# A change to a kernel

A Trainium2 kernel in raw Bass. Each change is traced through the code before it is run; then its result is given, and at the end why.

## The inputs

From the reference program:

~~~python
kernel_name = 'mk_flamingo_gated_d2_seqx_r4_b06db5'
~~~

The reference program's inputs, by name, type and shape:

~~~text
x: float32 [16, 128, 256]
ctx_1024: float32 [16, 128, 256]
g_xattn: float32 [2]
g_ffn: float32 [2]
L0_xattn_W_Q: float32 [256, 1024]
L0_xattn_W_K: float32 [256, 1024]
L0_xattn_W_V: float32 [256, 1024]
L0_xattn_W_O: float32 [1024, 256]
L0_ffn_gate_w: float32 [32, 256]
L0_ffn_gate_up_w: float32 [32, 256, 256]
L0_ffn_down_w: float32 [32, 256, 128]
L1_xattn_Wq: float32 [256, 256]
L1_xattn_bq: float32 [256]
L1_xattn_Wk: float32 [256, 256]
L1_xattn_bk: float32 [256]
L1_xattn_Wv: float32 [256, 256]
L1_xattn_bv: float32 [256]
L1_ffn_router_w: float32 [4, 256]
L1_ffn_rn_g: float32 [256]
L1_ffn_rn_b: float32 [256]
L1_ffn_w1: float32 [4, 256, 512]
L1_ffn_ln_g: float32 [4, 512]
L1_ffn_ln_b: float32 [4, 512]
L1_ffn_w2: float32 [4, 512, 256]
L1_ffn_on_g: float32 [256]
L1_ffn_on_b: float32 [256]
~~~

## The kernel

This version passes the check below. Parts that the changes do not touch are left out, as marked.

~~~python
from contextlib import ExitStack
import concourse.bass as bass
from concourse import mybir
F32 = mybir.dt.float32
F32R = mybir.dt.float32r
ALU = mybir.AluOpType
ACT = mybir.ActivationFunctionType
AX_X = mybir.AxisListType.X
P = 128
D = 256
KC = D // P
TOK = 2048
TILES = TOK // P
GT = 4
GW = GT * P
GROUPS = TILES // GT
HEADS, DH = 16, 64
HD = HEADS * DH
CH = HD // P
EXPERTS, TOPK, XD = 32, 8, 128
EG = 4
EGS = EXPERTS // EG
E1, H1 = 4, 512
HC1 = H1 // P
# ... lines 25 to 27 left out
def product(pe, out, stationary, moving, chunks, start=True, stop=True, skip=False):
    last = None
    for k in range(chunks):
        for n, (a, b) in enumerate(PASSES):
            last = pe.matmul(out, stationary(a, k), moving(b, k), start=start and k == 0 and n == 0,
                             stop=stop and k == chunks - 1 and n == 2, skip_group_check=skip)
    return last
class Space:
# ... lines 36 to 43 left out
    def sems(self, *names):
        return [self.stack.enter_context(self.nc.semaphore(f"{self.prefix}_{n}")) for n in names]
# ... lines 46 to 57 left out
A_WEIGHTS = {"wq": (KC, HD), "wk": (KC, HD), "wv": (KC, HD), "wo": (CH, D)}
A_WORK = {"v32": (GT, HD), "p32": (GT, 2, P), "vs32": (GT, 2, DH), "neg": (2, GT), "sums": (GT, 2), "rinv": (GT, 2), "unused": (2536,), "xn32": (GT, D)}
def stage_a(nc, dram, keep, region):
    x, xnT, ctxT, ident, tg = keep
    with ExitStack() as stack:
        sp_ = Space(nc, stack, "a")
        w = {n: sp_.pair(n, [P, *s]) for n, s in A_WEIGHTS.items()}
        raw, work = carve(region, A_WEIGHTS), carve(region, A_WORK)
# ... lines 66 to 75 left out
        stats = sp_.sb("stats", [P, GT, 6])
        mv = sp_.sb("mv", [P, GT, 2])
        ve = sp_.sb("ve", [P, GT])
        rstd = sp_.sb("rstd", [P, GT])
        neghalf = sp_.sb("neghalf", [P, GT])
        pad = sp_.sb("pad", [P, 4])
        neg, sums, rinv = (work[n] for n in ("neg", "sums", "rinv"))
# ... lines 83 to 86 left out
        g_in, ctx_in, wq_in, wk_in, wv_in, wo_in = sp_.sems("g_in", "ctx_in", "wq_in", "wk_in", "wv_in", "wo_in")
        x_in = sp_.sems(*[f"x_in{g}" for g in range(GROUPS)])
        split_hi, split_lo, split_v, ident_done = sp_.sems("split_hi", "split_lo", "split_v", "ident_done")
        job_done, act_hi, ring_done = sp_.sems("job_done", "act_hi", "ring_done")
        s_done, neg_done, exp_done, rinv_done, vs32_done = sp_.sems("s_done", "neg_done", "exp_done", "rinv_done", "vs32_done")
        vhi_done, vlo_done, phi_done, plo_done, pv_done = sp_.sems("vhi_done", "vlo_done", "phi_done", "plo_done", "pv_done")
        ohi_done, ot_done, o_done, x_upd, staged = sp_.sems("ohi_done", "ot_done", "o_done", "x_upd", "staged")
        st_done, mv_done, ve_done, rstd_done, xn_ready, held = sp_.sems("st_done", "mv_done", "ve_done", "rstd_done", "xn_ready", "held")
        JOBS0, HIS0 = 10, 6
        jobs, his = {}, {}
# ... lines 97 to 110 left out
        def _(sp):
            sp.dma_start(x[:, 0:GT, :], dram["x"][:, 0:GT, :]).then_inc(x_in[0], 16)
            sp.dma_start(ctx_raw[:, :, :], dram["ctxT"]).then_inc(ctx_in, 16)
            sp.dma_start(raw["wv"][:, :, :], dram["wv"]).then_inc(wv_in, 16)
            for g in range(1, GROUPS):
                sp.dma_start(x[:, GT * g:GT * g + GT, :], dram["x"][:, GT * g:GT * g + GT, :]).then_inc(x_in[g], 16)
        @block.gpsimd
        def _(pool):
            pool.memset(ident[:, :], 0.0).then_inc(ident_done, 1)
            pool.memset(neghalf[:, :], -0.5).then_inc(ident_done, 1)
# ... lines 121 to 123 left out
            def rsqrt(n):
                pool.wait_ge(ve_done, n + 1)
                pool.tensor_tensor(rstd[:, :], ve[:, :], neghalf[:, :], ALU.pow).then_inc(rstd_done, 1)
# ... lines 127 to 160 left out
        def _(act):
# ... lines 162 to 165 left out
            for name, sem in zip(SPLITS, (wq_in, ctx_in, wk_in)):
                act.wait_ge(sem, 16)
                hi, src = (ctxT[0], ctx_raw) if name == "ctx" else (w[name][0], raw[name])
                act.activation(hi[:, :, :], src[:, :, :], ACT.Copy).then_inc(split_hi, 1)
            act.wait_ge(g_in, 16)
            act.activation(tg[:, :], graw[:, :], ACT.Tanh).then_inc(g_in, 1)
            def ln_hi(job, kc, g):
                act.wait_ge(job_done, job + 1)
                act.activation(xnT[0][:, kc, bass.ds(g * GW, GW)], ring[kc][:, :], ACT.Copy).then_inc(act_hi, 1)
            def qk_hi(which, job, bank, buf, n):
                act.wait_ge(job_done, job + 1)
                if n is not None:
                    act.wait_ge(s_done, n)
                dst, scale = (qT, DH ** -0.5) if which == "q" else (kT, 1.0)
                act.activation(dst[buf][0][:, :], ring[bank][:, :], ACT.Copy, scale=scale).then_inc(act_hi, 1)
            def exps(n, part, first):
# ... lines 182 to 186 left out
                for b in range(2 * part, 2 * part + 2):
                    for j in range(2):
                        ins = act.activation(p32[:, b, j, :], psS[:, j, b, :], ACT.Exp, bias=neg[:, j, b:b + 1],
                                             accum_out=sums[:, b, j:j + 1])
                if part == 1:
                    ins.then_inc(exp_done, 1)
# ... lines 193 to 220 left out
        def _(dve):
# ... lines 222 to 225 left out
            def ln_stats(n, g, landed):
# ... lines 227 to 231 left out
                for t in range(GT):
                    dve.bn_stats(stats[:, t, :], x[:, gx * GT + t, :]).then_inc(st_done, 1)
# ... lines 234 to 236 left out
                for t in range(GT):
                    dve.bn_aggr(mv[:, t, :], stats[:, t, :]).then_inc(mv_done, 1)
                dve.wait_ge(mv_done, GT * n + GT)
                dve.tensor_scalar(ve[:, :], mv[:, :, 1], EPS_LN, None, ALU.add).then_inc(ve_done, 1)
            def ln_apply(n, gx):
                dve.wait_ge(rstd_done, n + 1)
                for t in range(GT):
                    dve.tensor_scalar(xn32[:, t, :], x[:, gx * GT + t, :], mv[:, t, 0:1], rstd[:, t:t + 1],
                                      ALU.subtract, ALU.mult).then_inc(xn_ready, 1)
# ... lines 246 to 250 left out
            def v_out(job, bank, t, half):
                dve.wait_ge(job_done, job + 1)
                dve.tensor_copy(v32[:, t, half * 512:half * 512 + 512], ring[bank][:, :]).then_inc(ring_done, 1)
            def qk_lo(which, hi, bank, buf):
                dve.wait_ge(act_hi, hi + 1)
                if which == "q":
                    dve.scalar_tensor_tensor(qT[buf][1][:, :], ring[bank][:, :], DH ** -0.5,
                                             qT[buf][0][:, :].bitcast(F32), ALU.mult, ALU.subtract).then_inc(ring_done, 1)
# ... lines 259 to 261 left out
            def minus_max(n):
                dve.wait_ge(s_done, n + 1)
                dve.tensor_reduce(neg[:, :, :], psS[:, :, :, :], AX_X, ALU.max, negate=True).then_inc(neg_done, 1)
            def scale_values(n, c, rows, first):
                dve.wait_ge(exp_done, n + 1)
                dve.reciprocal(rinv[:, :, :], sums[:, :, :]).then_inc(rinv_done, 1)
                dve.wait_ge(rinv_done, n + 1)
                dve.wait_ge(ring_done, rows)
                dve.tensor_tensor(vs32[:, :, :, :], v32[:, :, c * P:c * P + P].rearrange("p t (j d) -> p t j d", j=2),
                                  rinv[:, :, :].unsqueeze(3).broadcast_to([P, GT, 2, DH]), ALU.mult).then_inc(vs32_done, 1)
# ... lines 272 to 279 left out
            def out_lo(n):
                dve.wait_ge(ohi_done, 2 * n + 2)
                for j in range(2):
                    lanes = slice(DH * j, DH * j + DH)
                    ins = dve.tensor_tensor(oT[1][lanes, :, :], psV[lanes, :, P * j:P * j + P],
                                            oT[0][lanes, :, :].bitcast(F32), ALU.subtract)
                ins.then_inc(ot_done, 1)
# ... lines 287 to 311 left out
            with dve.Fori(0, GROUPS) as i:
# ... lines 313 to 331 left out
                dve.scalar_tensor_tensor(x[:, at, :], psO[:, :, :], tg[:, 0:1], x[:, at, :],
                                         ALU.mult, ALU.add).then_inc(x_upd, 1)
# ... lines 334 to 339 left out
        def _(pe):
            def ring_free(job, first=False):
                if not first:
                    pe.wait_ge(ring_done, job - 1)
# ... lines 344 to 354 left out
            def qk_job(which, job, bank, c, g):
                ring_free(job)
                src = xnT if which == "q" else ctxT
                wt = w["w" + which]
                product(pe, ring[bank][:, :], lambda a, k: wt[a][:, k, c * P:c * P + P],
                        lambda b, k: src[b][:, k, bass.ds(g * GW, GW)], KC).then_inc(job_done, 1)
# ... lines 361 to 417 left out
def stage_b(nc, dram, keep, region):
    x, xnT, ctxT, ident, tg = keep
    ITEMS = EG * GROUPS
    UP = KC * 2 * XD
    with ExitStack() as stack:
        sp_ = Space(nc, stack, "b")
# ... lines 424 to 427 left out
        neg = sp_.sb("neg", [P, TILES])
# ... lines 429 to 448 left out
        g_in, g_split, lg_done, r_done, ex_done, cT_ps, cT_done, cw_out, padded = sp_.sems(
            "g_in", "g_split", "lg_done", "r_done", "ex_done", "cT_ps", "cT_done", "cw_out", "padded")
        w_in, w_split, share_in0, share_in1, later_in = sp_.sems("w_in", "w_split", "share_in0", "share_in1", "later_in")
        share_in = [share_in0, share_in1]
        g_done, u_done, d_done, s_done, t_done, h_done, hhi_done, hlo_done, acc_done, yT_done, x_upd = sp_.sems(
# ... lines 454 to 462 left out
        def _(sp):
            def load_weights(eg):
                sp.dma_start(wraw[:, :], dram["moe"][eg, :, :]).then_inc(w_in, 16)
            def load_share(eg, tg_):
                rows = dram["shares"][bass.ds(eg * EG, EG), tg_ * GW:tg_ * GW + GW]
                sp.dma_start(share[tg_ % 2][:, :, :], rows.partition_broadcast(P)).then_inc(share_in[tg_ % 2], 16)
            load_weights(0)
            for n in LATER:
                sp.dma_start(later[n], dram[n]).then_inc(later_in, 16)
            sp.wait_ge(w_split, 2)
            load_weights(1)
            sp.wait_ge(cT_done, 1)
# ... lines 475 to 477 left out
            sp.wait_ge(cw_out, 16 * GT)
            load_share(0, 0)
            load_share(0, 1)
            with sp.Fori(0, EGS) as eg:
                for t in range(GROUPS):
                    sp.wait_ge(t_done, ITEMS * eg + EG * (t + 1))
                    load_share((eg + (t + 2) // GROUPS) % EGS, (t + 2) % GROUPS)
                    if t == 1:
                        sp.wait_ge(w_split, 2 * eg + 4)
                        load_weights((eg + 2) % EGS)
            sp.wait_ge(later_in, 16 * len(LATER))
            sp.wait_ge(w_in, 16 * (EGS + 2))
            sp.wait_ge(share_in[0], 16 * (2 * EGS + 1))
            sp.wait_ge(share_in[1], 16 * (2 * EGS + 1))
        @block.gpsimd
        def _(pool):
# ... lines 494 to 502 left out
            with pool.Fori(0, EGS // 2 - 1) as p:
                for q in range(2):
# ... lines 505 to 508 left out
                    pool.tensor_tensor(pad[:, 1:2], pad[:, 1:2], pad[:, 1:2], ALU.add).then_inc(padded, 1)
# ... lines 510 to 513 left out
        def _(act):
# ... lines 515 to 528 left out
        def _(dve):
# ... lines 530 to 539 left out
            def chain(ins):
                steps[0] += 1
                ins.then_inc(r_done, 1)
                dve.wait_ge(r_done, steps[0])
            def wide(a, n=EXPERTS):
# ... lines 545 to 547 left out
            dve.tensor_tensor(lg[:, :, :], logits, wide(neg[:, :]), ALU.add).then_inc(ex_done, 1)
            dve.wait_ge(ex_done, 2)
            for t in range(TILES):
                last = dve.max(top[:, t, :], ex[:, t, :])
            chain(last)
            for t in range(TILES):
                last = dve.match_replace(rest[:, t, :], top[:, t, :], ex[:, t, :], -1.0)
# ... lines 555 to 561 left out
            def add_up(t, buf):
                at = slice(t * GW, t * GW + GW)
                dve.tensor_tensor(acc[:, :, at], acc[:, :, at], psY[buf][:, :, :], ALU.add).then_inc(acc_done, 1)
            with dve.Fori(0, EGS // 2) as p:
                for k in range(2 * ITEMS):
# ... lines 567 to 571 left out
                    dve.tensor_tensor(weighted[:, :], silu[b][:, :], share[t % 2][:, e, :], ALU.mult).then_inc(t_done, 1)
                    dve.wait_ge(t_done, m + 1)
                    dve.wait_ge(u_done, m + 1)
                    dve.tensor_tensor(h32[b][:, :], weighted[:, :], psU[b][:, :], ALU.mult).then_inc(h_done, 1)
# ... lines 576 to 585 left out
            for g in range(GROUPS):
                dve.wait_ge(yT_done, g + 1)
                at = slice(g * GT, g * GT + GT)
                dve.scalar_tensor_tensor(x[:, at, :], psY[g % 2][:, :, :].rearrange("p k (t d) -> p (k t) d", d=D),
                                         tg[:, 2:3], x[:, at, :], ALU.mult, ALU.add).then_inc(x_upd, 1)
        @block.tensor
        def _(pe):
# ... lines 593 to 626 left out
            for g in range(GROUPS):
# ... lines 628 to 630 left out
                for t in range(GT):
                    for c in range(KC):
                        at = t * D + c * P
                        mm = pe.transpose(psY[g % 2][:, at // GW, at % GW:at % GW + P],
                                          acc[:, c, (g * GT + t) * P:(g * GT + t) * P + P], ident[:, :])
                mm.then_inc(yT_done, 1)
# ... lines 637 to 647 stand in the diff
    COUNTED = {"job": "KVNQSTUMRLt", "out": "KVNQTMRL", "t": "t", "hi": "KVNQTMR", "lo": "KVQR", "S": "S", "U": "U"}
    def __init__(self, jobs, before):
        self.jobs, self.before = jobs, before
    def count(self, what, name):
# ... lines 652 to 662 left out
def turns(i):
    def number(what, jobs):
        return sum(n[0] in Turns.COUNTED[what] for n in jobs)
    if i is None:
        return Turns(FIRST_JOBS, {w: 0 for w in Turns.COUNTED})
    before = {w: number(w, LOOP_JOBS) * i + number(w, FIRST_JOBS) for w in Turns.COUNTED}
# ... lines 669 to 675 stand in the diff
        wt = {n: sp_.pair(n, [P, *s]) for n, s in C_WEIGHTS.items()}
        router = sp_.pair("router", [P, KC, E1])
        router_raw = sp_.sb("router_raw", [P, KC, E1])
        xn32, p32, z32, oacc, out32 = (work[n] for n in ("xn32", "p32", "z32", "oacc", "out32"))
        f32, a32 = ([work[f"{n}_{b}"] for b in range(2)] for n in ("f32", "a32"))
# ... lines 681 to 685 left out
        v = sp_.pair("v", [P, GT, D])
        stage = sp_.sb("stage", [P, GT, 2, KC, P], F32R)
        pT = sp_.pair("pT", [P, GT, P])
        a = [sp_.pair(f"a{b}", [P, GW]) for b in range(2)]
        vec = {n: sp_.sb(n, [P, KC]) for n in ("bq", "bk", "rn_g", "rn_b")}
        vec |= {n: work[n] for n in ("ln_g", "ln_b")}
# ... lines 692 to 697 stand in the diff
        hid = [sp_.ps(f"hid{t}", [P, H1]) for t in range(GT)]
        psY = sp_.ps("y", [P, GT, D])
        small = ("router", "bq", "bk", "rn_g", "rn_b")
        w1_in, small_in, wide_in, w1_hi, w1_lo = sp_.sems("w1_in", "small_in", "wide_in", "w1_hi", "w1_lo")
        EARLY = ("aq", "ak", "av", "w2")
        w_hi, w_lo, masks, staged, job_done, act_hi, ring_done, lo_done = sp_.sems(
            "w_hi", "w_lo", "masks", "staged", "job_done", "act_hi", "ring_done", "lo_done")
        held, st_done, mv_done, ve_done, rstd_done, xn_ready = sp_.sems("held", "st_done", "mv_done", "ve_done", "rstd_done", "xn_ready")
        neg_done, exp_done, coef_done, x_c = sp_.sems("neg_done", "exp_done", "coef_done", "x_c")
# ... lines 707 to 713 stand in the diff
            return ring[r.parity(name)]
        block = stack.enter_context(nc.Block())
        @block.sync
        def _(sp):
            sp.dma_start(raw["w1"], dram["w1"]).then_inc(w1_in, 16)
            for n in small:
                dst = router_raw[:, :, :] if n == "router" else vec[n][:, :]
                sp.dma_start(dst, dram[n]).then_inc(small_in, 16)
            sp.wait_ge(w_lo, len(EARLY) + 1)
            for n in wide:
                sp.dma_start(wide[n], dram[n].partition_broadcast(P)).then_inc(wide_in, 16)
# ... lines 725 to 731 stand in the diff
        def _(pool):
            pool.memset(pad[:, 0:1], 0.0).then_inc(out_done, 1)
            pool.wait_ge(w_lo, len(EARLY) + 1)
            pool.memset(below[:, :, :, :], 0.0).then_inc(masks, 1)
            pool.memset(above[:, :, :, :], 0.0).then_inc(masks, 1)
            pool.memset(neghalf, -0.5).then_inc(masks, 1)
            pool.wait_ge(masks, 3)
            for e in range(E1):
                if e:
                    pool.memset(below[:, :, e, 0:e], 1.0).then_inc(masks, 1)
                if e < E1 - 1:
                    pool.memset(above[:, :, e, e + 1:E1], 1.0).then_inc(masks, 1)
            def stage_tiles(g, tiles=range(GT)):
                for t in tiles:
# ... lines 746 to 779 stand in the diff
                act.activation(wt[n][0][:, :, :], raw[n], ACT.Copy).then_inc(w_hi, 1)
            act.wait_ge(small_in, 16 * len(small))
            act.activation(router[0][:, :, :], router_raw[:, :, :], ACT.Copy).then_inc(w_hi, 1)
            act.wait_ge(w_lo, len(EARLY) + 1)
            def hi(r, name, dst):
                if name[0] in "KVQR":
                    act.wait_ge(ring_done, r.count("out", name))
                    src = f32[int(name[1])]
                else:
                    act.wait_ge(job_done, r.count("job", name))
                    src = of_bank(r, name)[:, 0:(2 * P if name[0] == "T" else GW)]
                if name[0] in "VT":
                    src = src.rearrange("p (t n) -> p t n", t=2)
                act.activation(dst, src, ACT.Copy).then_inc(act_hi, 1)
            def pairs(r, *names):
                for name in names:
                    c = int(name[1])
                    two = slice(2 * c, 2 * c + 2)
                    hi(r, name, {"K": kT[0][:, c, :], "N": nT[0][:, c, :], "Q": qT[0][:, c, :], "M": hT[0][:, c, :],
                                 "R": rT[0][:, c, :], "V": v[0][:, two, :], "T": pT[0][:, two, :]}[name[0]])
            def exps(r, n):
                act.wait_ge(neg_done, n + 1)
                for b in range(GT):
                    ins = act.activation(p32[:, b, :], of_bank(r, "S")[:, b * P:b * P + P], ACT.Exp, bias=neg[:, b:b + 1],
                                         accum_out=sums[:, b:b + 1])
                ins.then_inc(exp_done, 1)
            def normalise(n, turned):
                act.wait_ge(mr_done, n + 1)
                if turned is not None:
                    act.wait_ge(job_done, turned)
# ... lines 810 to 815 stand in the diff
                src = of_bank(r, f"t{e}{c}")[:, :]
                act.activation(a32[c % 2], src, ACT.Relu, scale=vec["ln_g"][:, k:k + 1], bias=vec["ln_b"][:, k:k + 1])
                act.activation(a[c % 2][0][:, :], src, ACT.Relu, scale=vec["ln_g"][:, k:k + 1],
                               bias=vec["ln_b"][:, k:k + 1]).then_inc(ahi_done, 1)
            def round_(i, last):
                r = turns(i)
# ... lines 822 to 830 stand in the diff
                relu(r, 0, 3)
                normalise(E1 * i + 1, r.count("job", "t03"))
                relu(r, 1, 0)
                relu(r, 1, 1)
                for _ in go:
                    pairs(r, "N0", "N1", "V0", "Q0")
                relu(r, 1, 2)
                for _ in go:
                    pairs(r, "Q1")
                relu(r, 1, 3)
                normalise(E1 * i + 2, r.count("job", "t13"))
                for _ in go:
                    pairs(r, "V1")
                relu(r, 2, 0)
                relu(r, 2, 1)
                for _ in go:
                    exps(r, i + 1)
                    pairs(r, "T0", "T1")
                relu(r, 2, 2)
                relu(r, 2, 3)
                normalise(E1 * i + 3, r.count("job", "t23"))
                for c in range(HC1):
                    relu(r, 3, c)
# ... lines 854 to 859 stand in the diff
            act.activation(wt["w1"][0][:, :, :], raw["w1"], ACT.Copy).then_inc(w1_hi, 1)
            exps(r, 0)
            pairs(r, "T0", "T1", "M0", "M1")
# ... lines 863 to 867 left out
        def _(dve):
# ... lines 869 to 876 left out
            dve.wait_ge(wide_in, 16 * (len(wide) + 2))
            dve.wait_ge(masks, MASKS)
            held_now = [0]
            def carry(base, sem, value):
                held_now[0] += 1
# ... lines 882 to 888 stand in the diff
                        dve.wait_ge(sem, value)
                    dve.bn_stats(stats[:, t, :], src_t).then_inc(st_done, 1)
                carry(base, st_done, GT * n + GT)
# ... lines 892 to 916 stand in the diff
                    c = int(name[1])
                    src, dst = of_bank(r, name)[:, :], f32[c]
                    if r.jobs is not FIRST_JOBS or name[0] != "K":
                        dve.wait_ge(lo_done, r.count("lo", name) - 1 - k)
                    dve.wait_ge(job_done, r.count("job", name))
                    if name[0] == "V":
                        ins = dve.tensor_tensor(dst.rearrange("p (t n) -> p t n", t=2), src.rearrange("p (t n) -> p t n", t=2),
                                                wide["bv"].unsqueeze(1).broadcast_to([P, 2, D]), ALU.add)
                    elif name[0] == "K":
                        ins = dve.tensor_scalar(dst, src, vec["bk"][:, c:c + 1], None, ALU.add)
                    elif name[0] == "Q":
                        ins = dve.tensor_scalar(dst, src, vec["bq"][:, c:c + 1], D ** -0.5, ALU.add, ALU.mult)
                    else:
                        ins = dve.tensor_scalar(dst, src, vec["rn_g"][:, c:c + 1], vec["rn_b"][:, c:c + 1],
                                                ALU.mult, ALU.add)
                    ins.then_inc(ring_done, 1)
            def lower(r, *names):
                for name in names:
                    c = int(name[1])
                    two = slice(2 * c, 2 * c + 2)
                    dst = {"K": kT, "N": nT, "Q": qT, "M": hT, "R": rT, "V": v, "T": pT}[name[0]]
                    up, low = (d[:, two, :] if name[0] in "VT" else d[:, c, :] for d in dst)
                    dve.wait_ge(act_hi, r.count("hi", name))
                    if name[0] in "KVQR":
                        src, sem = f32[c], lo_done
                    else:
                        src, sem = of_bank(r, name)[:, 0:(2 * P if name[0] == "T" else GW)], ring_done
                    if name[0] in "VT":
                        src = src.rearrange("p (t n) -> p t n", t=2)
                    dve.tensor_tensor(low, src, up.bitcast(F32), ALU.subtract).then_inc(sem, 1)
            def minus_max(r):
                dve.wait_ge(job_done, r.count("job", "S"))
                dve.tensor_reduce(neg[:, :], of_bank(r, "S")[:, :].rearrange("p (t n) -> p t n", t=GT), AX_X, ALU.max,
                                  negate=True).then_inc(neg_done, 1)
            def coefficients(n):
                dve.wait_ge(exp_done, n + 1)
                dve.reciprocal(coef[:, :], sums[:, :]).then_inc(coef_done, 1)
                dve.wait_ge(coef_done, 2 * n + 1)
                dve.tensor_scalar(coef[:, :], coef[:, :], tg[:, 1:2], None, ALU.mult).then_inc(coef_done, 1)
                dve.wait_ge(coef_done, 2 * n + 2)
            def add_attention(r, g, part):
                dve.wait_ge(job_done, r.count("job", f"U{part}"))
                for b in range(2):
                    at = g * GT + 2 * part + b
                    dve.scalar_tensor_tensor(x[:, at, :], of_bank(r, f"U{part}")[:, b * D:b * D + D],
                                             coef[:, 2 * part + b:2 * part + b + 1], x[:, at, :], ALU.mult, ALU.add).then_inc(x_c, 1)
            def gates(r, i):
                steps = [0]
                CHAIN = 15
                def chain(ins):
                    steps[0] += 1
                    ins.then_inc(w4_done, 1)
# ... lines 969 to 972 left out
                dve.wait_ge(job_done, r.count("job", "L"))
                chain(dve.tensor_reduce(s4[:, :], logits, AX_X, ALU.max, negate=True))
                dve.tensor_tensor(g4[:, :, :], logits, over(s4), ALU.add).then_inc(ring_done, 1)
                dve.wait_ge(e4_done, i + 1)
                chain(dve.tensor_reduce(z4[:, :], e4[:, :, :], AX_X, ALU.add))
                chain(dve.reciprocal(s4[:, :], z4[:, :]))
                chain(dve.tensor_tensor(e4[:, :, :], e4[:, :, :], over(s4), ALU.mult))
                mine = e4[:, :, :].unsqueeze(3).broadcast_to([P, GT, E1, E1])
                other = e4[:, :, :].unsqueeze(2).broadcast_to([P, GT, E1, E1])
                chain(dve.tensor_tensor(ge[:, :, :, :], other, mine, ALU.is_ge))
                chain(dve.tensor_tensor(ge[:, :, :, :], ge[:, :, :, :], below[:, :, :, :], ALU.mult))
                chain(dve.tensor_tensor(gt[:, :, :, :], other, mine, ALU.is_gt))
                chain(dve.tensor_tensor(gt[:, :, :, :], gt[:, :, :, :], above[:, :, :, :], ALU.mult))
                chain(dve.tensor_tensor(ge[:, :, :, :], ge[:, :, :, :], gt[:, :, :, :], ALU.add))
                chain(dve.tensor_reduce(rank[:, :, :], ge[:, :, :, :], AX_X, ALU.add))
                chain(dve.scalar_tensor_tensor(w4[:, :, :], rank[:, :, :], 1.5, e4[:, :, :], ALU.is_lt, ALU.mult))
                chain(dve.tensor_reduce(z4[:, :], w4[:, :, :], AX_X, ALU.add))
                chain(dve.tensor_scalar(z4[:, :], z4[:, :], EPS_GATE, None, ALU.add))
                chain(dve.reciprocal(s4[:, :], z4[:, :]))
                chain(dve.tensor_tensor(w4[:, :, :], w4[:, :, :], over(s4), ALU.mult))
                assert steps[0] == CHAIN
            def a_lo(i, e, c):
                dve.wait_ge(ahi_done, HC1 * (E1 * i + e) + c + 1)
                dve.tensor_tensor(a[c % 2][1][:, :], a32[c % 2], a[c % 2][0][:, :].bitcast(F32), ALU.subtract).then_inc(alo_done, 1)
            def add_expert(i, e):
                n = E1 * i + e
# ... lines 999 to 1001 left out
                for t in range(GT):
                    if e == 0:
                        dve.tensor_scalar(oacc[:, t, :], psY[:, t, :], w4[:, t, e:e + 1], None, ALU.mult).then_inc(y_sum, 1)
# ... lines 1005 to 1024 stand in the diff
                go = () if last else (r,)
                held_now[0] = 0
# ... lines 1027 to 1050 stand in the diff
                a_lo(i, 1, 2)
                for _ in go:
                    full(r, "Q1")
                    lower(r, "Q1")
                a_lo(i, 1, 3)
                for _ in go:
                    full(r, "V1")
                    lower(r, "V1")
                add_expert(i, 1)
                a_lo(i, 2, 0)
# ... lines 1061 to 1067 stand in the diff
                a_lo(i, 2, 2)
                for _ in go:
                    add_attention(r, i + 1, 0)
                a_lo(i, 2, 3)
                for _ in go:
                    add_attention(r, i + 1, 1)
# ... lines 1074 to 1096 stand in the diff
            minus_max(r)
            dve.wait_ge(w1_hi, 1)
            dve.tensor_tensor(wt["w1"][1][:, :, :], raw["w1"], wt["w1"][0][:, :, :].bitcast(F32), ALU.subtract).then_inc(w1_lo, 1)
            lower(r, "T0", "T1")
            coefficients(0)
# ... lines 1102 to 1111 stand in the diff
            round_(GROUPS - 1, True)
        @block.tensor
        def _(pe):
            pe.wait_ge(w_lo, len(EARLY) + 1)
# ... lines 1116 to 1121 left out
            def transposed(r, name, src, c):
                bank = turn(r, name)
                for t in range(GT):
                    mm = pe.transpose(bank[:, t * P:t * P + P], src[:, t, c * P:c * P + P], ident[:, :])
                mm.then_inc(job_done, 1)
            def job(r, name, g=None, ready=None):
                kind = name[0]
                if kind in "NMR":
                    pe.wait_ge(xn_ready, ready)
                    transposed(r, name, xn32, int(name[1]))
                    return
                bank = turn(r, name)
                c = int(name[1]) if len(name) > 1 else None
                if kind == "K":
                    mm = product(pe, bank[:, :], lambda p, k: wt["ak"][p][:, k, c * P:c * P + P],
                                 lambda p, k: ctxT[p][:, k, bass.ds(g * GW, GW)], KC)
                elif kind == "Q":
                    pe.wait_ge(ring_done, r.count("out", "N1"))
                    mm = product(pe, bank[:, :], lambda p, k: wt["aq"][p][:, k, c * P:c * P + P],
                                 lambda p, k: nT[p][:, k, :], KC)
                elif kind == "V":
                    for b in range(2):
                        mm = product(pe, bank[:, b * D:b * D + D], lambda p, k: stage[:, 2 * c + b, p, k, :],
                                     lambda p, k: wt["av"][p][:, k, :], KC)
                elif kind == "S":
                    pe.wait_ge(lo_done, r.count("lo", "Q1"))
                    for b in range(GT):
                        at = slice(b * P, b * P + P)
                        mm = product(pe, bank[:, at], lambda p, k: qT[p][:, k, at], lambda p, k: kT[p][:, k, at], KC)
                elif kind == "T":
                    pe.wait_ge(exp_done, r.count("S", "S"))
                    for b in range(2):
                        mm = pe.transpose(bank[:, b * P:b * P + P], p32[:, 2 * c + b, :], ident[:, :])
                elif kind == "U":
                    pe.wait_ge(ring_done, r.count("out", f"T{c}"))
                    if c == 1:
                        pe.wait_ge(lo_done, r.count("lo", "V1"))
                    for b in range(2):
                        mm = product(pe, bank[:, b * D:b * D + D], lambda p, k: pT[p][:, 2 * c + b, :],
                                     lambda p, k: v[p][:, 2 * c + b, :], 1)
                elif kind == "L":
                    pe.wait_ge(lo_done, r.count("lo", "R1"))
                    for t in range(GT):
                        mm = product(pe, bank[:, t * E1:t * E1 + E1], lambda p, k: rT[p][:, k, t * P:t * P + P],
                                     lambda p, k: router[p][:, k, :], KC)
                mm.then_inc(job_done, 1)
            def hidden(e, tiles):
                for t in tiles:
                    product(pe, hid[t][:, :], lambda p, k: hT[p][:, k, t * P:t * P + P],
                            lambda p, k: wt["w1"][p][:, e, k * H1:k * H1 + H1], KC).then_inc(hid_done, 1)
            def second(i, e, c):
                pe.wait_ge(alo_done, HC1 * (E1 * i + e) + c + 1)
                if c == 0 and e:
                    pe.wait_ge(y_sum, GT * (E1 * i + e))
                for t in range(GT):
                    for n, (p, q) in enumerate(PASSES):
                        mm = pe.matmul(psY[:, t, :], a[c % 2][p][:, t * P:t * P + P], wt["w2"][q][:, e, c * D:c * D + D],
                                       start=c == 0 and n == 0 and t % 2 == 0, stop=c == HC1 - 1 and n == 2,
                                       skip_group_check=True)
                if c == HC1 - 1:
                    mm.then_inc(y_done, 1)
            def round_(i, last):
                r = turns(i)
                def jobs(*names, **more):
                    if not last:
                        for name in names:
                            job(r, name, **more)
                def turned(e, c):
                    transposed(r, f"t{e}{c}", z32, c)
# ... lines 1191 to 1204 stand in the diff
                turned(0, 3)
                second(i, 0, 2)
                second(i, 0, 3)
# ... lines 1208 to 1214 stand in the diff
                jobs("V0")
                hidden(2, (2, 3))
                jobs("Q0")
                second(i, 1, 0)
                turned(1, 2)
                jobs("Q1")
# ... lines 1221 to 1224 left out
                jobs("V1")
# ... lines 1226 to 1229 left out
                hidden(3, range(GT))
# ... lines 1231 to 1241 left out
                turned(3, 1)
                second(i, 3, 0)
                turned(3, 2)
# ... lines 1245 to 1251 stand in the diff
                    hidden(0, range(GT))
            r = turns(None)
            for name in ("K0", "K1"):
                job(r, name, g=0)
            job(r, "V0")
            job(r, "V1")
            for name in ("N0", "N1"):
                job(r, name, ready=GT)
            for name in ("Q0", "Q1", "S", "T0", "T1", "U0", "U1"):
                job(r, name)
            for name in ("M0", "M1"):
                job(r, name, ready=2 * GT)
            pe.wait_ge(ring_done, r.count("out", "M1"))
            pe.wait_ge(w1_lo, 1)
            hidden(0, range(GT))
# ... lines 1267 to 1269 left out
def program(nc, dram):
    with ExitStack() as stack:
        keep = Space(nc, stack, "all")
        x = keep.sb("x", [P, TILES, D])
        ctxT = keep.pair("ctxT", [P, KC, TOK])
        ident = keep.sb("ident", [P, P])
        tg = keep.sb("tg", [P, 4])
        region = keep.sb("region", [P, sum(a * b for a, b in C_WEIGHTS.values())])
        with ExitStack() as first:
            xnT = Space(nc, first, "ab").pair("xnT", [P, KC, TOK])
            stage_a(nc, dram, (x, xnT, ctxT, ident, tg), region)
# ... lines 1281 to 1322 left out
~~~

## The check

Each version is built for the chip and then run in the instruction-level simulator with its race detector on. The run must end, and the outputs must be finite and agree with the reference within bounds. A version can fail by a data race, a semaphore race, a deadlock, NaN or inf, wrong values, a read of memory that it has not written, or a refusal by the build. The simulator fills memory that was never written with NaN and refuses most reads of bytes that still belong to an earlier tile. The race detector takes semaphore waits and drains, with what follows from them, as order. Queue order serves between TensorE's matmuls and transposes, except in the row-tile case below; on another engine it does not order a compute instruction's write after an earlier compute instruction's read, whatever the distance. It also counts as data races, when nothing orders them, two engines on one PSUM bank and 32-partition quadrant, reads included; two matmuls from different row tiles of one tiling mode into one bank and quadrant; and two Pool instructions in which different Q7 cores both read or both write the same 16 partitions, the cores being counted from each operand's start partition. A wait on an engine's compute instruction covers its earlier compute instructions. Most reads of SBUF or PSUM bytes last written under another tensor's name are refused, padding included.

## Change 1, to the kernel above

~~~diff
--- before.py
+++ after.py
@@ -637,11 +637,11 @@
 C_WEIGHTS = {"w1": (E1, KC * H1), "w2": (E1, HC1 * D), "aq": (KC, D), "ak": (KC, D), "av": (KC, D)}
 C_WORK = {"z32": (GT, H1), "oacc": (GT, D), "out32": (GT, D), "xn32": (GT, D), "f32_0": (GW,), "f32_1": (GW,), "p32": (GT, P),
           "a32_0": (GW,), "a32_1": (GW,), "bv": (D,), "on_g": (D,), "on_b": (D,), "ln_g": (E1 * HC1,), "ln_b": (E1 * HC1,),
-          "stats": (GT, 6), "mv": (GT, 2), "rstd": (GT,), "ve": (GT,), "neghalf": (GT,), "zs": (GT,), "mr": (GT,), "neg": (GT,), "sums": (GT,), "coef": (GT,),
+          "stats": (GT, 6), "mv": (GT, 2), "rstd": (GT,), "ve": (GT,), "neghalf": (GT,), "mvo": (GT, 2), "veo": (GT,), "os": (GT,), "om": (GT,), "zs": (GT,), "mr": (GT,), "neg": (GT,), "sums": (GT,), "coef": (GT,),
           "g4": (GT, E1), "e4": (GT, E1), "rank": (GT, E1), "w4": (GT, E1), "z4": (GT,), "s4": (GT,),
           "below": (GT, E1, E1), "above": (GT, E1, E1), "ge": (GT, E1, E1), "gt": (GT, E1, E1)}
 FIRST_JOBS = "K0 K1 V0 V1 N0 N1 Q0 Q1 S T0 T1 U0 U1 M0 M1".split()
-LOOP_JOBS = ("K0 K1 R0 R1 t00 t01 L t02 t03  t10 t11 N0 N1 V0 Q0 t12 Q1 t13 V1  "
+LOOP_JOBS = ("K0 K1 t00 t01 R0 R1 L t02 t03  t10 t11 N0 N1 V0 Q0 t12 Q1 t13 V1  "
              "t20 t21 S T0 T1 t22 U0 t23 U1  t30 t31 t32 t33 M0 M1").split()
 LAST_JOBS = [n for n in LOOP_JOBS if n[0] in "tRL"]
 class Turns:
@@ -669,7 +669,7 @@
     return Turns(LAST_JOBS if isinstance(i, int) else LOOP_JOBS, before)
 def stage_cd(nc, dram, keep, region):
     x, _, ctxT, ident, tg = keep
-    LNS0, LNS = 4, 8
+    LNS0, LNS = 3, 8
     with ExitStack() as stack:
         sp_ = Space(nc, stack, "c")
         raw, work = carve(region, C_WEIGHTS), carve(region, C_WORK)
@@ -692,6 +692,7 @@
         wide = {n: work[n] for n in ("bv", "on_g", "on_b")}
         pad = sp_.sb("pad", [P, 4])
         stats, mv, ve, neghalf, rstd, zs, mr, neg, sums, coef = (work[n] for n in ("stats", "mv", "ve", "neghalf", "rstd", "zs", "mr", "neg", "sums", "coef"))
+        mvo, veo, os_, om = (work[n] for n in ("mvo", "veo", "os", "om"))
         g4, e4, rank, w4, z4, s4 = (work[n] for n in ("g4", "e4", "rank", "w4", "z4", "s4"))
         below, above, ge, gt = (work[n] for n in ("below", "above", "ge", "gt"))
         ring = [sp_.ps(f"ring{b}", [P, GW]) for b in range(2)]
@@ -707,7 +708,7 @@
         e4_done, w4_done = sp_.sems("e4_done", "w4_done")
         hid_done, mr_done, z_done, ahi_done, alo_done, y_done, y_sum = sp_.sems(
             "hid_done", "mr_done", "z_done", "ahi_done", "alo_done", "y_done", "y_sum")
-        o_step, out_done = sp_.sems("o_step", "out_done")
+        o_step, out_done, om_done, normed = sp_.sems("o_step", "out_done", "om_done", "normed")
         out_of = {"out": ring_done, "t": ahi_done, "S": exp_done, "U": x_c}
         MASKS = 3 + 2 * (E1 - 1)
         def of_bank(r, name):
@@ -725,7 +726,7 @@
             for n in ("ln_g", "ln_b"):
                 sp.dma_start(vec[n], dram[n]).then_inc(wide_in, 16)
             with sp.Fori(0, GROUPS) as i:
-                sp.wait_ge(o_step, 7 * i + 7)
+                sp.wait_ge(o_step, 3 * i + 5)
                 sp.dma_start(dram["out"].rearrange("(g t) p d -> g p t d", t=GT)[i, :, :, :], out32).then_inc(out_done, 16)
             sp.wait_ge(out_done, 16 * GROUPS + 1)
         @block.gpsimd
@@ -746,34 +747,44 @@
                     for part in range(2):
                         pool.tensor_copy(stage[:, t, part, :, :], ctxT[part][:, :, bass.ds(g * GW + t * P, P)].bitcast(F32)
                                          ).then_inc(staged, 1)
-            def rsqrt(n, dst=rstd):
+            def rsqrt(n, dst=rstd, ve=ve):
                 pool.wait_ge(ve_done, n + 1)
                 pool.tensor_tensor(dst, ve, neghalf, ALU.pow).then_inc(rstd_done, 1)
+            def output(i):
+                pool.wait_ge(normed, i + 1)
+                pool.tensor_tensor(out32, out32, wide["on_g"].unsqueeze(1).broadcast_to([P, GT, D]), ALU.mult).then_inc(o_step, 1)
+                pool.wait_ge(o_step, 3 * i + 3)
+                pool.tensor_tensor(out32, out32, wide["on_b"].unsqueeze(1).broadcast_to([P, GT, D]), ALU.add).then_inc(o_step, 1)
+                pool.wait_ge(o_step, 3 * i + 4)
+                pool.tensor_tensor(out32, out32, x[:, bass.ds(i * GT, GT), :], ALU.add).then_inc(o_step, 1)
             stage_tiles(0)
             rsqrt(0)
             pool.wait_ge(job_done, turns(None).count("job", "V1"))
             stage_tiles(1)
             rsqrt(1)
-            rsqrt(2)
-            rsqrt(3, zs)
+            rsqrt(2, zs)
+            pool.wait_ge(o_step, 2)
             with pool.Fori(0, GROUPS - 1) as i:
                 n = LNS * i + LNS0
-                rsqrt(n, zs)
-                rsqrt(n + 1)
-                rsqrt(n + 2, zs)
+                rsqrt(n)
+                rsqrt(n + 1, zs)
+                rsqrt(n + 2)
+                rsqrt(n + 3, zs)
                 pool.wait_ge(job_done, turns(i).count("job", "V1"))
                 stage_tiles((i + 2) % GROUPS, (0, 1))
-                rsqrt(n + 3, zs)
+                rsqrt(n + 4, zs)
                 stage_tiles((i + 2) % GROUPS, (2,))
-                rsqrt(n + 4)
+                rsqrt(n + 5)
                 stage_tiles((i + 2) % GROUPS, (3,))
-                rsqrt(n + 5)
-                rsqrt(n + 6, zs)
-                rsqrt(n + 7)
+                rsqrt(n + 6, os_, veo)
+                rsqrt(n + 7, zs)
+                output(i)
             n = LNS * (GROUPS - 1) + LNS0
+            rsqrt(n)
             for e in range(1, E1):
-                rsqrt(n + e - 1, zs)
-            rsqrt(n + E1 - 1)
+                rsqrt(n + e, zs)
+            rsqrt(n + E1, os_, veo)
+            output(GROUPS - 1)
         @block.scalar
         def _(act):
             for n in EARLY:
@@ -810,6 +821,12 @@
                 for t in range(GT):
                     ins = act.activation(z32[:, t, :], hid[t][:, :], ACT.Identity, scale=zs[:, t:t + 1], bias=mr[:, t:t + 1])
                 ins.then_inc(z_done, 1)
+            def normalise_output(i):
+                act.wait_ge(om_done, i + 1)
+                act.wait_ge(out_done, 16 * i + 1)
+                for t in range(GT):
+                    ins = act.activation(out32[:, t, :], oacc[:, t, :], ACT.Identity, scale=os_[:, t:t + 1], bias=om[:, t:t + 1])
+                ins.then_inc(normed, 1)
             def relu(r, e, c):
                 k = e * HC1 + c
                 act.wait_ge(job_done, r.count("job", f"t{e}{c}"))
@@ -822,9 +839,9 @@
                 go = () if last else (r,)
                 for _ in go:
                     pairs(r, "K0", "K1")
-                pairs(r, "R0", "R1")
                 relu(r, 0, 0)
                 relu(r, 0, 1)
+                pairs(r, "R0", "R1")
                 act.wait_ge(ring_done, r.count("out", "L"))
                 act.activation(e4[:, :, :], g4[:, :, :], ACT.Exp).then_inc(e4_done, 1)
                 relu(r, 0, 2)
@@ -854,6 +871,7 @@
                 for _ in go:
                     pairs(r, "M0", "M1")
                     normalise(E1 * i + 4, r.count("job", "t33"))
+                normalise_output(i)
             r = turns(None)
             pairs(r, "K0", "K1", "V0", "V1", "N0", "N1", "Q0", "Q1")
             act.wait_ge(w1_in, 16)
@@ -882,7 +900,7 @@
                 dve.wait_ge(held, base + held_now[0])
                 dve.wait_ge(sem, value)
                 dve.memset(pad[:, 1:2], 0.0).then_inc(held, 1)
-            def moments(n, base, src):
+            def moments(n, base, src, mv=mv):
                 for t in range(GT):
                     src_t, sem, value = src(t)
                     if sem is not None:
@@ -892,25 +910,28 @@
                 for t in range(GT):
                     dve.bn_aggr(mv[:, t, :], stats[:, t, :]).then_inc(mv_done, 1)
                 dve.wait_ge(mv_done, GT * n + GT)
-            def spread(n):
+            def spread(n, mv=mv, ve=ve):
                 dve.tensor_scalar(ve, mv[:, :, 1], EPS_LN, None, ALU.add).then_inc(ve_done, 1)
-                dve.wait_ge(rstd_done, n + 1)
             def ln_apply(dst, src, sem):
                 for t in range(GT):
                     dve.tensor_scalar(dst[:, t, :], src(t), mv[:, t, 0:1], rstd[:, t:t + 1],
                                       ALU.subtract, ALU.mult).then_inc(sem, 1)
-            def norm_x(n, base, g):
+            def x_moments(n, base, g):
                 moments(n, base, lambda t: (x[:, g * GT + t, :], None, None))
                 spread(n)
+            def x_apply(n, g):
+                dve.wait_ge(rstd_done, n + 1)
                 ln_apply(xn32, lambda t: x[:, g * GT + t, :], xn_ready)
             def norm_h(n, base, ready):
                 carry(base, xn_ready, ready)
                 moments(n, base, lambda t: (xn32[:, t, :], None, None))
                 spread(n)
+                dve.wait_ge(rstd_done, n + 1)
                 ln_apply(xn32, lambda t: xn32[:, t, :], xn_ready)
             def norm_hidden(n, base, expert):
                 moments(n, base, lambda t: (hid[t][:, :], hid_done, GT * expert + t + 1))
                 spread(n)
+                dve.wait_ge(rstd_done, n + 1)
                 dve.scalar_tensor_tensor(mr[:, :], mv[:, :, 0], -1.0, zs[:, :], ALU.mult, ALU.mult).then_inc(mr_done, 1)
             def full(r, *names):
                 for k, name in enumerate(names):
@@ -1005,20 +1026,14 @@
                     else:
                         dve.scalar_tensor_tensor(oacc[:, t, :], psY[:, t, :], w4[:, t, e:e + 1], oacc[:, t, :],
                                                  ALU.mult, ALU.add).then_inc(y_sum, 1)
-            def output(n, base, i):
+            def output_moments(n, base, i):
                 carry(base, y_sum, GT * E1 * (i + 1))
-                moments(n, base, lambda t: (oacc[:, t, :], None, None))
-                spread(n)
-                dve.wait_ge(out_done, 16 * i + 1)
-                ln_apply(out32, lambda t: oacc[:, t, :], o_step)
-                dve.wait_ge(o_step, 7 * i + GT)
-                dve.tensor_tensor(out32, out32, wide["on_g"].unsqueeze(1).broadcast_to([P, GT, D]), ALU.mult).then_inc(o_step, 1)
-                dve.wait_ge(o_step, 7 * i + GT + 1)
-                dve.tensor_tensor(out32, out32, wide["on_b"].unsqueeze(1).broadcast_to([P, GT, D]), ALU.add).then_inc(o_step, 1)
-                dve.wait_ge(o_step, 7 * i + GT + 2)
-                dve.scalar_tensor_tensor(out32, out32, tg[:, 3:4], x[:, bass.ds(i * GT, GT), :],
-                                         ALU.mult, ALU.add).then_inc(o_step, 1)
-            HELD0, HELD = 6, 11
+                moments(n, base, lambda t: (oacc[:, t, :], None, None), mvo)
+                spread(n, mvo, veo)
+            def output_shift(n, i):
+                dve.wait_ge(rstd_done, n + 1)
+                dve.scalar_tensor_tensor(om, mvo[:, :, 0], -1.0, os_, ALU.mult, ALU.mult).then_inc(om_done, 1)
+            HELD0, HELD = 4, 11
             def round_(i, last):
                 r = turns(i)
                 n, base = LNS * i + LNS0, HELD * i + HELD0
@@ -1027,24 +1042,27 @@
                 for _ in go:
                     full(r, "K0", "K1")
                     lower(r, "K0", "K1")
+                norm_h(n, base, 3 * GT * i + 2 * GT)
+                a_lo(i, 0, 0)
+                a_lo(i, 0, 1)
                 full(r, "R0", "R1")
                 lower(r, "R0", "R1")
-                a_lo(i, 0, 0)
-                a_lo(i, 0, 1)
                 gates(r, i)
-                norm_hidden(n, base, E1 * i + 1)
+                norm_hidden(n + 1, base, E1 * i + 1)
                 a_lo(i, 0, 2)
                 a_lo(i, 0, 3)
                 for _ in go:
-                    norm_x(n + 1, base, i + 1)
+                    x_moments(n + 2, base, i + 1)
                 add_expert(i, 0)
+                for _ in go:
+                    x_apply(n + 2, i + 1)
                 a_lo(i, 1, 0)
                 a_lo(i, 1, 1)
                 for _ in go:
                     lower(r, "N0", "N1")
                     full(r, "V0")
                     lower(r, "V0")
-                norm_hidden(n + (1 if last else 2), base, E1 * i + 2)
+                norm_hidden(n + (2 if last else 3), base, E1 * i + 2)
                 for _ in go:
                     full(r, "Q0")
                     lower(r, "Q0")
@@ -1061,7 +1079,7 @@
                 a_lo(i, 2, 1)
                 for _ in go:
                     minus_max(r)
-                norm_hidden(n + (2 if last else 3), base, E1 * i + 3)
+                norm_hidden(n + (3 if last else 4), base, E1 * i + 3)
                 for _ in go:
                     lower(r, "T0", "T1")
                     coefficients(i + 1)
@@ -1074,23 +1092,28 @@
                 add_expert(i, 2)
                 for _ in go:
                     carry(base, x_c, GT * (i + 2))
-                    norm_x(n + 4, base, i + 1)
-                for c in range(HC1):
-                    a_lo(i, 3, c)
+                    x_moments(n + 5, base, i + 1)
+                a_lo(i, 3, 0)
+                a_lo(i, 3, 1)
+                for _ in go:
+                    x_apply(n + 5, i + 1)
+                a_lo(i, 3, 2)
+                a_lo(i, 3, 3)
                 for _ in go:
                     lower(r, "M0", "M1")
-                    norm_h(n + 5, base, 12 * i + 20)
                 add_expert(i, 3)
-                for _ in go:
-                    norm_hidden(n + 6, base, E1 * i + 4)
-                output(n + (3 if last else 7), base, i)
+                output_moments(n + (4 if last else 6), base, i)
+                for _ in go:
+                    norm_hidden(n + 7, base, E1 * i + 4)
+                output_shift(n + (4 if last else 6), i)
                 assert last or held_now[0] == HELD
             r = turns(None)
             full(r, "K0", "K1")
             lower(r, "K0", "K1")
             full(r, "V0", "V1")
             lower(r, "V0", "V1")
-            norm_x(0, 0, 0)
+            x_moments(0, 0, 0)
+            x_apply(0, 0)
             lower(r, "N0", "N1")
             full(r, "Q0", "Q1")
             lower(r, "Q0", "Q1")
@@ -1102,10 +1125,12 @@
             add_attention(r, 0, 0)
             add_attention(r, 0, 1)
             carry(0, x_c, GT)
-            norm_x(1, 0, 0)
+            x_moments(1, 0, 0)
+            x_apply(1, 0)
             lower(r, "M0", "M1")
-            norm_h(2, 0, 2 * GT)
-            norm_hidden(3, 0, 0)
+            for n in ("on_g", "on_b"):
+                dve.tensor_scalar(wide[n], wide[n], tg[:, 3:4], None, ALU.mult).then_inc(o_step, 1)
+            norm_hidden(2, 0, 0)
             assert held_now[0] == HELD0
             with dve.Fori(0, GROUPS - 1) as i:
                 round_(i, False)
@@ -1191,14 +1216,14 @@
                 def z_ready(e):
                     pe.wait_ge(z_done, E1 * i + e + 1)
                 jobs("K0", "K1", g=i + 1)
-                for name in ("R0", "R1"):
-                    job(r, name, ready=12 * i + 12)
                 z_ready(0)
                 turned(0, 0)
                 turned(0, 1)
                 hidden(1, (0, 1))
+                for name in ("R0", "R1"):
+                    job(r, name, ready=3 * GT * i + 3 * GT)
+                hidden(1, (2, 3))
                 job(r, "L")
-                hidden(1, (2, 3))
                 second(i, 0, 0)
                 turned(0, 2)
                 second(i, 0, 1)
@@ -1208,7 +1233,7 @@
                 z_ready(1)
                 turned(1, 0)
                 turned(1, 1)
-                jobs("N0", "N1", ready=12 * i + 16)
+                jobs("N0", "N1", ready=3 * GT * i + 4 * GT)
                 hidden(2, (0, 1))
                 if not last:
                     pe.wait_ge(staged, 2 * GT * (i + 2))
@@ -1245,7 +1270,7 @@
                 second(i, 3, 1)
                 turned(3, 3)
                 second(i, 3, 2)
-                jobs("M0", "M1", ready=12 * i + 20)
+                jobs("M0", "M1", ready=3 * GT * i + 5 * GT)
                 second(i, 3, 3)
                 if not last:
                     pe.wait_ge(ring_done, r.count("out", "M1"))
~~~

### Trace

**1. Hunks in order.**
- C_WORK gains `mvo`, `veo`, `os`, `om`. LOOP_JOBS puts t00 t01 before R0 R1. LNS0 goes from 4 to 3.
- `om_done` and `normed` are added. SP waits `o_step` at `3 * i + 5`.
- Pool: `rsqrt` takes `ve`, a new `output` writes `out32`, and the rsqrt order changes.
- ACT: `normalise_output` writes `out32`. R pairs move after two relus.
- DVE: `norm_x` is split into moments and apply. `norm_h` moves to the head of the round. `output` becomes `output_moments` and `output_shift`. `on_g` and `on_b` are scaled in place. HELD0 goes from 6 to 4.
- PE: R0, R1 and L move. The `ready` values are rewritten.

**2. Space and aliasing.** Region holds 4096 + 4096 + 3·512 = 9728 floats. C_WORK is 8480 up to `ln_b`, then 84 of statistics (20 new), 72 of gate values and 256 of masks: 8892. It fits. `z32`, `oacc` and `out32` fill 0 to 4095, exactly raw `w1`; the new names lie over raw `aq`, whose splits come under `w_lo`. Pool passes `pool.wait_ge(w_lo, len(EARLY) + 1)` before any write there. Closed.

**3. Statistics numbering.** DVE before the loop: 0, 1, 2, so LNS0 = 3. A round takes n (norm_h), n+1 (hidden), n+2 (x), n+3, n+4 (hidden), n+5 (x), n+6 (output), n+7 (hidden): 8 = LNS. Pool's destinations in that order are rstd, zs, rstd, zs, zs, rstd, os, zs, matching each reader. Last round: n, n+1, n+2, n+3, n+4 on DVE; Pool does `rsqrt(n)`, three into zs, then os. Equal.

**4. Carry counts.** Start: x_moments 1, the x_c carry 1, x_moments 1, hidden 1 = 4 = HELD0. Round: norm_h 2, hidden 4, x_moments 2, x_c 1, output 2 = 11 = HELD. The asserts hold.

**5. xn_ready.** Two applies give 8. Round 0: norm_h waits 8 and raises it to 12 (R waits 12), x_apply to 16 (N waits 16), x_apply to 20 (M waits 20). Round 1 norm_h waits 12 + 8 = 20. Round 3 waits 36 + 8 = 44 after 8 + 3·12 = 44, and R waits 48. Agreed.

**6. xn32 overwritten too early?** norm_h rewrites it after M was transposed; `lower(r, "M0", "M1")` waits `act_hi`, which follows `job_done` of M on ACT. Apply n+2 follows full R's `job_done` wait; apply n+5 follows lower N. PE's reads are over each time.

**7. mv, rstd and ve across the split applies.** Between `x_moments(n + 2, ...)` and `x_apply(n + 2, i + 1)` stands only `add_expert`, which leaves mv and stats alone; between the n+5 pair only `a_lo`. The next bn_aggr into mv comes after a carry that waits `st_done` on later bn_stats, so the apply's reads are covered. Spread no longer waits for Pool: may ve be rewritten while Pool reads it? x_apply waits `rstd_done` before the next spread into ve; output uses veo, and `output_shift` waits before the next round's veo write. Pool's next rstd write waits a later `ve_done`, which covers the apply reading rstd. Closed.

**8. The mvo, os and om cycle.** `output_shift` waits `rstd_done` n+7 in a loop round, reads os and mvo, writes om. ACT waits `om_done`, so os, om and oacc are ready. Next round's os write on Pool stands after `pool.wait_ge(normed, i + 1)`, covering ACT's reads. Next om write waits that rsqrt's `rstd_done`, so it too follows `normed`. mvo is rewritten after a `st_done` wait covering output_shift.

**9. oacc: ACT now reads it; can DVE's next add_expert overwrite it?** Before `add_expert(i + 1, 0)` DVE runs `a_lo(i + 1, 0, 0)`, waiting `ahi_done` of a relu that ACT issues after `normalise_output(i)`. A wait on that relu covers the earlier reads.

**10. o_step and out32.** DVE adds 2 before the loop, and Pool waits 2 before its own increments, so no mixture can satisfy that wait. Round 0: Pool reaches 3, waits 3; 4, waits 4; 5; SP waits 5. Round 1: 6, 7, 8, waits 6, 7, 8. Round 3: 12, 13, 14, SP waits 14. Each Pool step waits for its predecessor, and all operands start at the same partition. ACT rewrites out32 after `out_done` 16·i + 1: 1 from the memset, then 17 after the first store, behind all of Pool's steps. SP's final 65 is unchanged.

**11. Operands and arithmetic.** Pool's three operations have SBUF operands only; the Trainium skill forbids Pool PSUM. `on_g` and `on_b` arrive under `wide_in`, awaited by DVE, are scaled by `tg[:, 3:4]`, and Pool reads them after o_step 2. The result is norm·g·t + b·t + x, equal to t·(norm·g + b) + x. The scale os with shift −mean·os is the same normalisation. x of group i was last written by DVE in an earlier phase; `normed` through `om_done` orders it. add_attention in the next round targets i+2.

**12. Ring order.** PE issues K0 K1 t00 t01 R0 R1 L t02 t03, as LOOP_JOBS has it; the count stays 34, so parity is kept, and L keeps its bank. R0 takes t00's bank; `out_of` gives `ahi_done` for t, incremented after both relu reads. L takes R0's bank, released by full's `ring_done`. The "out", "hi" and "lo" sequences contain no t, so their orders are unaltered. The bodies of `count` and `turn` are left out; nothing printed conflicts with them.

**13. Circular waits?** Head of a round: DVE full K needs PE's K; lower K needs ACT. norm_h needs Pool's rsqrt(n), behind `output(i-1)`, behind ACT's normalise_output, behind DVE's output_shift, already issued. PE does t00, t01 on an earlier z_done; ACT relus them; DVE a_lo; PE R; DVE full R; ACT pairs; DVE lower; PE L. At the tail, output_moments needs only y_sum, PE's hidden(0) needs lower M, norm_hidden needs Pool n+7, then output_shift. ACT's `normalise` needs mr_done, given before output_shift. No cycle. Pool's V1 wait stands before rsqrt(n+4), and PE's V1 precedes everything of that norm.

**14. zs rewritten early?** rsqrt(n+1) waits DVE stats of hidden(1), which PE starts after `z_ready(0)`, so ACT's reads ended. The same holds for the later experts.

**15. Weighing.** No fault was found. The riskiest new access is ACT's read of oacc against DVE's next-round write, closed by a_lo's `ahi_done` wait. Residual doubt lies in the unprinted turn and count code. The forecast is a pass.

Verdict before the run: it passes the check (chance of passing: 84 in 100).

### Result

The version passed the check.

## Why change 1 passed

A near version failed with a data race:

~~~text
RaceCondition: Single-core race (core 0)
WRITE(all_region) without proper synchronization with prior op READ(all_region) which is Pool instruction #163, but this WRITE is only synchronized with Pool instructions through #160.
Prior Instruction I-3823 :  PL TensorTensor wait:S[c_ve_done]>=R[Pool_tmp_3820] out=[dt.float32@all_region_set+8532:[[9728, 128], [1, 4]]] in=[dt.float32@all_region_set+8516:[[9728, 128], [1, 4]], dt.float32@all_region_set+8520:[[9728, 128], [1, 4]]] op=AluOpType.pow  update:S[c_rstd_done]++1
[cut]
~~~

From that version to this one:

~~~diff
--- before.py
+++ after.py
@@ -638,5 +638,5 @@
 C_WORK = {"z32": (GT, H1), "oacc": (GT, D), "out32": (GT, D), "xn32": (GT, D), "f32_0": (GW,), "f32_1": (GW,), "p32": (GT, P),
           "a32_0": (GW,), "a32_1": (GW,), "bv": (D,), "on_g": (D,), "on_b": (D,), "ln_g": (E1 * HC1,), "ln_b": (E1 * HC1,),
-          "stats": (GT, 6), "mv": (GT, 2), "rstd": (GT,), "ve": (GT,), "neghalf": (GT,), "mvo": (GT, 2), "os": (GT,), "om": (GT,), "zs": (GT,), "mr": (GT,), "neg": (GT,), "sums": (GT,), "coef": (GT,),
+          "stats": (GT, 6), "mv": (GT, 2), "rstd": (GT,), "ve": (GT,), "neghalf": (GT,), "mvo": (GT, 2), "veo": (GT,), "os": (GT,), "om": (GT,), "zs": (GT,), "mr": (GT,), "neg": (GT,), "sums": (GT,), "coef": (GT,),
           "g4": (GT, E1), "e4": (GT, E1), "rank": (GT, E1), "w4": (GT, E1), "z4": (GT,), "s4": (GT,),
           "below": (GT, E1, E1), "above": (GT, E1, E1), "ge": (GT, E1, E1), "gt": (GT, E1, E1)}
@@ -693,5 +693,5 @@
         pad = sp_.sb("pad", [P, 4])
         stats, mv, ve, neghalf, rstd, zs, mr, neg, sums, coef = (work[n] for n in ("stats", "mv", "ve", "neghalf", "rstd", "zs", "mr", "neg", "sums", "coef"))
-        mvo, os_, om = (work[n] for n in ("mvo", "os", "om"))
+        mvo, veo, os_, om = (work[n] for n in ("mvo", "veo", "os", "om"))
         g4, e4, rank, w4, z4, s4 = (work[n] for n in ("g4", "e4", "rank", "w4", "z4", "s4"))
         below, above, ge, gt = (work[n] for n in ("below", "above", "ge", "gt"))
@@ -748,5 +748,5 @@
                         pool.tensor_copy(stage[:, t, part, :, :], ctxT[part][:, :, bass.ds(g * GW + t * P, P)].bitcast(F32)
                                          ).then_inc(staged, 1)
-            def rsqrt(n, dst=rstd):
+            def rsqrt(n, dst=rstd, ve=ve):
                 pool.wait_ge(ve_done, n + 1)
                 pool.tensor_tensor(dst, ve, neghalf, ALU.pow).then_inc(rstd_done, 1)
@@ -777,5 +777,5 @@
                 rsqrt(n + 5)
                 stage_tiles((i + 2) % GROUPS, (3,))
-                rsqrt(n + 6, os_)
+                rsqrt(n + 6, os_, veo)
                 rsqrt(n + 7, zs)
                 output(i)
@@ -784,5 +784,5 @@
             for e in range(1, E1):
                 rsqrt(n + e, zs)
-            rsqrt(n + E1, os_)
+            rsqrt(n + E1, os_, veo)
             output(GROUPS - 1)
         @block.scalar
@@ -911,5 +911,5 @@
                     dve.bn_aggr(mv[:, t, :], stats[:, t, :]).then_inc(mv_done, 1)
                 dve.wait_ge(mv_done, GT * n + GT)
-            def spread(n, mv=mv):
+            def spread(n, mv=mv, ve=ve):
                 dve.tensor_scalar(ve, mv[:, :, 1], EPS_LN, None, ALU.add).then_inc(ve_done, 1)
             def ln_apply(dst, src, sem):
@@ -1030,5 +1030,5 @@
                 carry(base, y_sum, GT * E1 * (i + 1))
                 moments(n, base, lambda t: (oacc[:, t, :], None, None), mvo)
-                spread(n, mvo)
+                spread(n, mvo, veo)
             def output_shift(n, i):
                 dve.wait_ge(rstd_done, n + 1)
~~~

The change drops `dve.wait_ge(rstd_done, n + 1)` from `spread`. In the kernel before the change, that wait kept every later write of `ve` behind Pool's read of it. Now `output_moments` issues its spread, and in a loop round `norm_hidden(n + 7, base, E1 * i + 4)` issues another with no `rstd_done` wait between. The carries there order DVE work, not Pool's read.

The near version shared `ve` between the two. Its C_WORK without `veo` puts `ve` at 8516, `neghalf` at 8520, `mvo` at 8524 and `os` at 8532. The message's Pool instruction reads 8516 and 8520, writes 8532 and waits for a value held in a register, as in the loop and not in the last round, so it is `rsqrt(n + 6, os_)`. The writer is cut from the message; likely it is the `spread` inside `norm_hidden(n + 7, ...)`.

The passing version keeps it right with `spread(n, mvo, veo)` and `rsqrt(n + 6, os_, veo)`, plus `rsqrt(n + E1, os_, veo)` in the last round. The next `veo` write follows the wait in `output_shift`; the `rstd_done` waits in `x_apply`, `norm_h` and `norm_hidden` guard `ve`. The deciding rule comes from the check and its message: DVE's write must be ordered after Pool's read by a wait.

On a chip. No chip run of this version is shown, and a pass in the simulator leaves that open.

The trace in hindsight. The forecast was right. Step 7 decided it: it asked whether `ve` may be rewritten while Pool reads it, and closed that with "output uses veo", the very line that the near version lacks. Step 15 ranked the `oacc` access as riskiest, although the `ve` pair was the closer call.

The recounted totals hold: 8892 of 9728 floats, 11 carries, 34 jobs, 44 and 48 on `xn_ready`, 14 on `o_step`. Step 12 rested partly on the unprinted `count` and `turn` code; the result settles that doubt for the simulator. Step 14's "The same holds" is also closed by printed lines: `a_lo(i, 2, 1)` precedes the stats of expert 3.

To carry over. When a wait is taken out of a shared helper so that its result is consumed later, find every pair of calls that now run with no wait between them, and check that the second does not rewrite a buffer that another engine still reads for the first.
